# A change to a kernel

A Trainium2 kernel in raw Bass. Each change is traced through the code before it is run; then its result is given, and at the end why.

## The inputs

From the reference program:

~~~python
kernel_name = 'mk_seq_postln_d1_jaxref_r4_fa05a4'
~~~

The reference program's inputs, by name, type and shape:

~~~text
L0_attn_x: float32 [8, 1024, 256]
L0_attn_Wq: float32 [256, 256]
L0_attn_bq: float32 [256]
L0_attn_Wk: float32 [256, 256]
L0_attn_bk: float32 [256]
L0_attn_Wv: float32 [256, 256]
L0_attn_bv: float32 [256]
L0_attn_Wo: float32 [256, 256]
L0_attn_bo: float32 [256]
L0_ffn_router_w0: float32 [256, 32]
L0_ffn_wg0: float32 [32, 256, 128]
L0_ffn_wu0: float32 [32, 256, 128]
L0_ffn_wd0: float32 [32, 128, 256]
L0_ffn_router_w1: float32 [256, 32]
L0_ffn_wg1: float32 [32, 256, 128]
L0_ffn_wu1: float32 [32, 256, 128]
L0_ffn_wd1: float32 [32, 128, 256]
~~~

## The kernel

This version passes the check below. Parts that the changes do not touch are left out, as marked.

~~~python
import numpy as np
import math
import concourse.bass as bass
from concourse import mybir
from contextlib import ExitStack
F32, BF16, I32, U32 = mybir.dt.float32, mybir.dt.bfloat16, mybir.dt.int32, mybir.dt.uint32
F32R = mybir.dt.float32r
ALU, ACT, AX = mybir.AluOpType, mybir.ActivationFunctionType, mybir.AxisListType
P = 128
L, D, H, DH = 1024, 256, 16, 16
DC = D // P
G = 4
HALF = 512
KC = L // P
UPB = H // G
STEPS = (L // HALF) * KC
SPB = UPB * STEPS
LEAD = STEPS + 6
NPART, NTERM = 2, 3
Q_RUNS, K_RUNS = ((0, 0, 1), (1, 0, 2)), ((0, 0, 2), (2, 0, 1))
ROWS = NTERM * DH
# ... lines 22 to 24 left out
STACK_DMAS = 2 * (len(Q_RUNS) + len(K_RUNS))
FIRST_STACK_DMAS = 2 * NTERM * G
UNREAD = 19
NSTK = 3
NBR, NAR, NPR = 3, 2, 3
VW = DH + 1
PV_LAG = 2
TOP12 = -4096
EPS = 1e-5
NE, HID, NG, TOPK = 32, 128, 2, 2
# ... lines 35 to 42 left out
    at, out = 0, {}
# ... lines 44 to 55 left out
def schedule(nb):
    b_jobs, a_jobs = {}, {}
    put = lambda jobs, t, *job: jobs.setdefault(t, []).append(job)
    for b in range(nb):
# ... lines 60 to 71 stand in the diff
        for i in range(KC):
            put(a_jobs, at["O"] + i, "O", b, i)
        for i in range(KC // 2):
            put(b_jobs, at["T"] + i // at["rate"], "T", b, i)
            put(a_jobs, at["L"] + i // at["rate"], "L", b, i)
        put(a_jobs, at["R"], "R", b)
    put(a_jobs, chain_at(nb, nb - 2)["E"], "E")
    return b_jobs, a_jobs
# ... lines 80 to 87 stand in the diff
                  rank_sums=50, choices=52, table=53, E=55)
        rate = 2
# ... lines 90 to 99 stand in the diff
NSET = 7
SPILL = 3 * P
# ... lines 102 to 110 stand in the diff
NSP = 2 * NY
DEN_AT, NORM_AT, O_AT, SCALE_AT, T_AT, L_AT, TOP_AT, R_AT = 2, 10, 15, 26, 27, 31, 36, 44
OWNER_AT, LIST_AT, MARK_AT, STAGE_AT, W1_AT = (58, 94), (51, 80), 41, 33, 98
TABLE_STEPS, TABLE_RATE = 30, (6, 2)
FIRST_AT, LAST_AT, ADD_LAG = 9, 7, 4
AHEAD = 8
NGU, HT_LAG, DOWN_LAG = 3, 2, 3
# ... lines 118 to 126 left out
def program(nc, nb, dram, cols, width):
    b_jobs, a_jobs = schedule(nb)
# ... lines 129 to 139 left out
    b_no, a_no, nb_all, na_all = {}, {}, 0, 0
# ... lines 141 to 156 left out
    with ExitStack() as ctx:
        ps = lambda name, shape: ctx.enter_context(nc.psum_tensor(name, shape, F32))
        sem = lambda name: ctx.enter_context(nc.semaphore(name))
        class Region:
            def __init__(self, at, end):
                self.at, self.end = at, end
            def tensor(self, name, shape, dt=F32):
                t = nc.alloc_sbuf_tensor_at(name + "_sb", shape, dt, offset=self.at)
                self.at += -(-math.prod(shape[1:]) * (2 if dt == BF16 else 4) // 32) * 32
                assert self.at <= self.end, (name, self.at, self.end)
                return t
        kept = Region(SBUF_FROM, SBUF_TO)
        sb = kept.tensor
# ... lines 170 to 178 left out
        early_row = sb("early_row", [2, P], I32)
        WGU, WD, WE = NE * DC * 2 * HID, D, NE // WCHUNK
        w0_at = kept.at
        w1_at = w0_at + 4 * (WGU + (NE + WE) * WD) + 576
# ... lines 183 to 195 stand in the diff
        assert w0.at == w0_at + 4 * (WGU + WE * WD)
        q_stack[0], k_stack[0] = sb("q_stack0", [P, PAIRS_U, L]), sb("k_stack0", [P, PAIRS_U, L])
        o_feat, v_sb = [None] * 2, [None] * 2
        o_feat[0] = sb("o_feat0", [P, DC, L])
        v_sb[0] = sb("v_sb0", [P, KC * H * VW + DH])
        w1 = Region(w1_at, t_at)
        sb = w1.tensor
# ... lines 203 to 207 left out
        v_sb[1] = sb("v_sb1", [P, KC * H * VW + DH])
# ... lines 209 to 221 left out
        router = sb("router", [P, DC, NG * NE])
# ... lines 223 to 227 left out
        sb = attn.tensor
# ... lines 229 to 237 left out
        exps = shifted
# ... lines 239 to 245 stand in the diff
        ps_b = [ps(f"ps_b{i}", [P, HALF]) for i in range(NBR)]
        ps_o = ps("ps_o", [P, HALF])
# ... lines 248 to 257 left out
        def a_place(n):
            if n < a_lone:
# ... lines 260 to 265 stand in the diff
        s_set, s_ones = sem("constants_made"), sem("ones_made")
        s_bfill, s_bdrain = sem("b_filled"), sem("b_drained")
        s_afill, s_adrain = sem("a_filled"), sem("a_drained")
        s_pv, s_ocp = sem("pv_done"), sem("o_copied")
        s_den = sem("den_moved")
        s_oraw = sem("o_raw_out")
        s_swap, s_parts = sem("swapped_in"), sem("parts_out")
        s_pool, s_mask = sem("pool_step"), sem("upper_parts_made")
        s_stack = [sem(f"stack_in{i}") for i in range(NSTK)]
# ... lines 275 to 281 left out
        s_stage, s_marked = [sem(f"stage_in{i}") for i in range(2)], sem("stage_marked")
        s_list = [sem(f"rows_listed{i}") for i in range(2)]
        s_table, s_owner = sem("table_step"), sem("owners_made")
        consts = keep["consts"]
        last_use = lambda b: max(slot for slot, which, t in uses if which and t // KC == b)
        scale_at = lambda b: last_use(b) + ADD_LAG + 5
# ... lines 288 to 295 stand in the diff
            pool_order.append((SPB * b + (57 if b < nb - 1 else SPB), "bias_y", (b,)))
            if b < nb - 1:
                pool_order.append((SPB * (b + 1) + 11, "norm_o", (b,)))
                pool_order.append((chain_at(nb, b)["choose"], "choose", (b,)))
                pool_order.append((chain_at(nb, b)["rank_sums"], "rank_sums", (b,)))
                for t in range(KC):
                    pool_order.append((list_at(nb, b, t)[0], "list", (b, t)))
        pool_order.sort(key=lambda x: x[0])
# ... lines 304 to 310 stand in the diff
            if n == 0:
                eng.wait_ge(s_low, 2)
            else:
                eng.wait_ge(s_pool, split_done(n))
        listed_before = lambda b, t: 16 * (LISTS * (b * KC // 2 + (t // 2 if b < nb - 2 else 0)) + (TOPK * (t // 2) if b == nb - 2 else 0))
        stack_full = lambda u: 16 * (STACK_DMAS * (u // NSTK + 1) + (FIRST_STACK_DMAS - STACK_DMAS if u % NSTK == 0 else 0))
# ... lines 317 to 321 left out
                eng.wait_ge(s_swap, 16 * 2 * (2 * n + which - 1))
# ... lines 323 to 355 stand in the diff
                f, swapped, part = feat[which], swapped_of(0, 0, which), parts[which]
                for h in range(2):
                    half = slice(h * HALF, (h + 1) * HALF)
                    vec.wait_ge(s_bdrain, b_no["QK"[which], 0, 0, 2 * h + 1] + 1)
# ... lines 360 to 444 left out
        def attention_sync(sp):
            sp.dma_start(bias[:], dram["bias"][:]).then_inc(s_wq, 16)
            sp.dma_start(w_q[:], dram["w_q"][:]).then_inc(s_wq, 16)
            first_x(sp, 1)
            first_x(sp, 3)
            for dst, src in ((trig[:], "trig"), (consts[:], "consts"), (w_v[:], "w_v"), (w_o[:], "w_o"), (bo_row[:], "bo_row"),
# ... lines 451 to 457 stand in the diff
                    wait_split(sp, b * DC + c - 1)
                for lo, hi in ((0, P // 2), (P // 2, 0)):
                    sp.dma_start(swapped_of(b, c, which)[lo:lo + P // 2, :], feat[which][hi:hi + P // 2, :]).then_inc(s_swap, 16)
            def first_swap():
                for which in range(2):
                    for h in range(2):
                        half = slice(h * HALF, (h + 1) * HALF)
                        sp.wait_ge(s_bdrain, b_no["QK"[which], 0, 0, 2 * h + 1] + 1)
                        for lo, hi in ((0, P // 2), (P // 2, 0)):
                            sp.dma_start(swapped_of(0, 0, which)[lo:lo + P // 2, half],
                                         feat[which][hi:hi + P // 2, half]).then_inc(s_first_swap[which][h], 16)
# ... lines 469 to 478 stand in the diff
                first_part(sp, 0, 0, slice(6, 8))
# ... lines 480 to 482 left out
            def stack(u):
# ... lines 484 to 489 left out
                for stk, which, runs in ((q_stack, 0, Q_RUNS), (k_stack, 1, K_RUNS)):
                    src = dram["parts"][b * DC + c, which].rearrange("t (r j) l -> (t r) j l", j=2 * G)
# ... lines 492 to 517 left out
            def blank(i):
# ... lines 519 to 522 left out
                if at == 0:
                    spill = dram["rows"][g][NE * region(nb):, :].rearrange("(e r) w -> r e w", e=2)
# ... lines 525 to 533 stand in the diff
                    sp.wait_ge(s_bfill, b_no[("T", b - 1, KC // 2 - 1)] + 1)
# ... lines 535 to 541 left out
            def stage_in(b, t):
# ... lines 543 to 545 left out
                    sp.wait_ge(s_list[t % 2], listed_before(b, t))
# ... lines 547 to 553 stand in the diff
                    sp.wait_ge(s_bfill, b_no[("S", STEPS * (n_units - 2) - 1, heads_of(STEPS * (n_units - 2) - 1)[-1])] + 1)
                load_gate_up(sp, c)
            def first_down(c):
                if c < 4:
                    sp.wait_ge(s_bfill, b_no[("S", STEPS * (n_units - 1) - 1, heads_of(STEPS * (n_units - 1) - 1)[-1])] + 1)
# ... lines 559 to 569 left out
            for b in range(nb):
                for c in range(DC):
# ... lines 572 to 579 left out
                    for g in (2 * c, 2 * c + 1):
# ... lines 581 to 583 left out
                        else:
                            turns.append((t + 12, 0, first_stack, ()))
                turns.append((SPB * b + 54, 4, residual, (b,)))
                if b + 1 < nb:
# ... lines 588 to 594 stand in the diff
            for u in range(n_units):
                turns.append((STEPS * u - 3, 2, max_row, (u,)))
                if u + 1 < n_units:
                    turns.append((STEPS * (u + 1) + 2, 3, o_out, (sp, u)))
# ... lines 599 to 607 left out
        def attention_gpsimd(pool):
# ... lines 609 to 621 left out
            for _, name, args in pool_order:
                if name == "split" and args == (0, 0):
                    wait_split(pool, 0)
# ... lines 625 to 632 stand in the diff
                    pool.tensor_tensor(y[:, :, :], y[:, :, :], bo_row[:, :].unsqueeze(1).to_broadcast([P, KC, D]),
                                       ALU.add).then_inc(s_pool, 1)
                elif name == "norm_o":
# ... lines 636 to 654 left out
        def attention_scalar(act):
# ... lines 656 to 660 left out
            def arrived():
                filled[0] += 1
                act.wait_ge(s_bfill, filled[0])
# ... lines 664 to 686 stand in the diff
                if u:
                    act.wait_ge(s_mrow, 16 * 2 * NPART * u)
                act.activation(max_rows[:, :], src[0:G * KC * NPART, 0:P], ACT.Copy).then_inc(s_bdrain, 1)
            first_x(act, 0)
            first_x(act, 2)
            act.dma_start(w_k[:], dram["w_k"][:]).then_inc(s_wk, 16)
            for t in range(first, steps_end):
# ... lines 694 to 710 left out
                for name, *args in b_jobs.get(t, []):
# ... lines 712 to 715 left out
                    elif name == "T":
                        columns(*args)
                    else:
# ... lines 719 to 725 stand in the diff
                            act.activation(y[:, a, :], y[:, a, :], ACT.Identity, bias=shift[:, a:a + 1],
                                           scale=rstd[:, a:a + 1]).then_inc(s_scaled, 1)
                    if t == at["exp"]:
                        act.wait_ge(s_top, TOP_STEPS * (b + 1))
                        act.activation(exps[:, :], shifted[:, :], ACT.Exp).then_inc(s_eexp, 1)
        def attention_tensor(pe):
            b_next, a_next = [0], [0]
            def b_tile():
                n = b_next[0]
                b_next[0] += 1
                bank, b_last, a_last = b_place(n)
                if a_last is not None:
                    pe.wait_ge(s_adrain, a_last + 1)
                elif b_last >= 0:
                    pe.wait_ge(s_bdrain, b_last + 1)
                return bank
            def a_tile():
                n = a_next[0]
                a_next[0] += 1
                bank, last = a_place(n)
# ... lines 746 to 756 stand in the diff
                    pe.wait_ge(s_wk, 16)
                w = (w_q, w_k)[which]
                for dc in range(DC):
# ... lines 760 to 773 stand in the diff
                pe.wait_ge(s_scaled, KC * (b + 1))
                for a in range(2):
                    for dc in range(DC):
                        at = (a * DC + dc) * P
                        ins = pe.transpose(out[:, at:at + P], y[:, 2 * i + a, dc * P:(dc + 1) * P], con("ident"))
                ins.then_inc(s_bfill, 1)
# ... lines 780 to 786 left out
            def project_out(b, i):
                out = a_tile()
                pe.wait_ge(s_pool, norm_o_done(b))
                for c in range(DC):
                    ins = pe.matmul(out[:, 0, 0:D], o_feat[b % 2][:, c, i * P:(i + 1) * P], w_o[:, c, :],
                                    start=c == 0, stop=c == DC - 1)
                ins.then_inc(s_afill, 1)
            def route(b, i):
                out = a_tile()
# ... lines 796 to 802 stand in the diff
                out = a_tile()
                pe.wait_ge(s_route, ROUTE_STEPS * (b + 1))
                for half, lhs in enumerate((ones_bf, tri_bf)):
                    for kk in range(TOPK):
                        ins = pe.matmul(out[:, half, :], lhs[:, :], hot[kk][:, :, :, :].rearrange("p g t e -> p (g t e)"),
# ... lines 808 to 825 left out
            def score(ta, side, kh, out):
# ... lines 827 to 831 left out
                ins = pe.matmul(out[:, kh, :], q_stack[u % NSTK][lo:lo + ROWS, jj, qt * P:(qt + 1) * P].bitcast(F32R),
                                k_stack[u % NSTK][lo:lo + ROWS, jj, kh * HALF:(kh + 1) * HALF].bitcast(F32R),
                                start=True, stop=True)
                if kh == 1:
                    ins.then_inc(s_afill, 1)
            def pv(t, lo, hi):
                u, s = divmod(t, STEPS)
                b, g = divmod(u, UPB)
                kc = s % KC
# ... lines 841 to 847 stand in the diff
                for j in range(G):
                    at = (kc * H + g * G + j) * VW
                    ins = pe.matmul(ps_o[32 * j:32 * j + 32, lo:hi], v[:, at:at + 32], probs[t % NPR][:, j, lo:hi],
                                    start=kc == 0, stop=kc == KC - 1)
                if hi == HALF:
                    ins.then_inc(s_pv, 1)
            for t in range(first, steps_end):
# ... lines 855 to 858 left out
                for k in range(2):
# ... lines 860 to 865 left out
                    if 0 <= t - PV_LAG < n_steps:
                        if in_a and 0 < (t - PV_LAG) % KC < KC - 1 and not b_jobs.get(t) and not a_jobs.get(t):
                            pv(t - PV_LAG, k * HALF // 2, (k + 1) * HALF // 2)
# ... lines 869 to 876 stand in the diff
                        columns(*args)
                    else:
                        maxima_rows(*args)
# ... lines 880 to 890 left out
        def attention_vector(vec):
# ... lines 892 to 910 left out
            def take_early():
                src = arrived()
                vec.tensor_copy(early_row[:, :], src[0:2, 0, 0:P]).then_inc(s_adrain, 1)
            def split_max(u):
                vec.wait_ge(s_adrain, a_no[("A", STEPS * (u + 1) - 1)] + 2)
                if u:
                    vec.wait_ge(s_bfill, b_no[("M", u - 1)] + 1)
                vec.tensor_scalar(max_parts[:, :, 0, :].bitcast(I32), maxima[u % 2][:, :, :].bitcast(I32), TOP12, None,
                                  ALU.bitwise_and).then_inc(s_max, 1)
                vec.wait_ge(s_max, MAX_STEPS * u + 1)
# ... lines 921 to 933 stand in the diff
                    vec.wait_ge(s_adrain, a_no[("O", b, i)] + 1)
                    vec.bn_stats(stats[:, i, :], y[:, i, :]).then_inc(s_norm, 1)
                    yield 5
                vec.wait_ge(s_norm, at + KC)
                for i in range(KC):
                    vec.bn_aggr(mean_var[:, i, :], stats[:, i, :]).then_inc(s_norm, 1)
                    yield 1
                vec.wait_ge(s_norm, at + 2 * KC)
                yield from inverse_root(vec, s_norm, at + 2 * KC, mean_var[:, :, 1], rstd, half_var, newton)
                vec.wait_ge(s_norm, at + 2 * KC + 12)
                vec.scalar_tensor_tensor(shift[:, :], mean_var[:, :, 0], -1.0, rstd[:, :], ALU.mult, ALU.mult).then_inc(s_norm, 1)
                yield 1
            def top2(b):
                n = KC * NG
                at = TOP_STEPS * b
# ... lines 949 to 959 stand in the diff
                vec.tensor_tensor(shifted[:, n * NE:], top_val[:, :, 1], top_val[:, :, 0], ALU.subtract).then_inc(s_top, 1)
                yield 1
            def route(b):
                n = KC * NG
                at = ROUTE_STEPS * b
                vec.wait_ge(s_eexp, b + 1)
                vec.tensor_reduce(denom[:, :], exps[:, 0:n * NE].rearrange("p (a e) -> p a e", e=NE), AX.X, ALU.add).then_inc(s_route, 1)
                yield 6
                vec.wait_ge(s_route, at + 1)
                vec.reciprocal(denom[:, :], denom[:, :]).then_inc(s_route, 1)
                yield 1
            def marks(b):
                half = slice(b % 2 * KC, (b % 2 + 1) * KC)
                vec.wait_ge(s_route, ROUTE_STEPS * b + 6)
                for kk in range(TOPK):
                    vec.tensor_tensor(hot[kk][:, :, :, :],
                                      con("iota")[:, 0:NE].unsqueeze(1).unsqueeze(1).to_broadcast([P, NG, KC, NE]),
                                      keep["expert"][:, kk, :, half].unsqueeze(3).to_broadcast([P, NG, KC, NE]),
                                      ALU.is_equal).then_inc(s_route, 1)
                    yield 6
            def ranks(b):
                at = RANK_STEPS * b
                vec.wait_ge(s_rank, at + 1)
                vec.wait_ge(s_adrain, a_no[("R", b)] + 1)
                vec.tensor_tensor_scan(incl[:, :], scan_bf[:, :], totals[:, :], 0.0, ALU.mult, ALU.add).then_inc(s_rank, 1)
                yield 6
# ... lines 986 to 989 left out
            def ranks_of_choices(b):
                at = RANK_STEPS * b
                half = slice(b % 2 * KC, (b % 2 + 1) * KC)
                rr = rank_of[:, :].rearrange("p (g t e) -> p g t e", g=NG, t=KC)
                ii = incl[:, :].rearrange("p (g t e) -> p g t e", g=NG, t=KC)
                vec.wait_ge(s_rank, at + 8)
                vec.tensor_reduce(keep["rank"][:, 0, :, half], ii, AX.X, ALU.add).then_inc(s_rank, 1)
                yield 6
                vec.tensor_reduce(keep["rank"][:, 1, :, half], rr, AX.X, ALU.add).then_inc(s_rank, 1)
                yield 6
                vec.wait_ge(s_rank, at + 10)
                if b >= 2:
                    for i in range(2):
                        vec.wait_ge(s_list[i], 16 * LISTS * KC // 2 * (b - 1))
                vec.scalar_tensor_tensor(listed[:, :, :, half], keep["expert"][:, :, :, half], float(region(nb)),
                                         keep["rank"][:, :, :, half], ALU.mult, ALU.add).then_inc(s_rank, 1)
# ... lines 1006 to 1041 stand in the diff
            by_batch = [keep["tag"][:, kk, :, 0].rearrange("p (b t) -> p b t", t=KC) for kk in range(TOPK)]
            for kk in range(TOPK):
# ... lines 1044 to 1075 left out
        sb = tiles.tensor
# ... lines 1077 to 1206 left out
        ps_h, ps_y, ps_id = ps_b[0], [ps_b[1], ps_o], ps_o
# ... lines 1208 to 1453 left out
        def finish_scalar(act):
# ... lines 1455 to 1467 left out
            def rows_out(m):
# ... lines 1469 to 1473 left out
                act.activation(y_rows[m % NY][:, :], y_bank(m)[:, 0:D], ACT.Copy).then_inc(s_yr, 1)
            def drains():
# ... lines 1476 to 1482 stand in the diff
                    yield DEN_AT + 3 + i
                    spread_inverse(act, b, range(4 * i + 1, 4 * i + 4, 2))
                for i in range(2):
                    yield SCALE_AT + i
                    act.wait_ge(s_norm, NORM_STEPS * nb)
                    for a in range(4 * i, 4 * i + 4):
                        act.activation(y[:, a, :], y[:, a, :], ACT.Identity, bias=shift[:, a:a + 1],
                                       scale=rstd[:, a:a + 1]).then_inc(s_scaled, 1)
# ... lines 1491 to 1523 left out
        def finish_tensor(pe):
# ... lines 1525 to 1568 left out
            def project_out(i):
                pe.wait_ge(s_norm2, 2 * DC)
                for c in range(DC):
                    ins = pe.matmul(ps_id[:, 0:D], o_feat[b % 2][:, c, i * P:(i + 1) * P], w_o[:, c, :],
                                    start=c == 0, stop=c == DC - 1)
                ins.then_inc(s_cfill, 1)
            def transpose_x1(i):
                pe.wait_ge(s_scaled, KC * b + 2 * (i + 1))
                for a in range(2):
                    for dc in range(DC):
                        at = (a * DC + dc) * P
                        ins = pe.transpose(ps_id[:, at:at + P], y[:, 2 * i + a, dc * P:(dc + 1) * P], con("ident"))
                ins.then_inc(s_cfill, 1)
# ... lines 1582 to 1588 stand in the diff
                pe.wait_ge(s_route, ROUTE_STEPS * nb)
                for kk in range(TOPK):
                    ins = pe.matmul(ps_id[:, :], (ones_bf, tri_bf)[i][:, :], hot[kk][:, :, :, :].rearrange("p g t e -> p (g t e)"),
                                    start=kk == 0, stop=kk == TOPK - 1)
                ins.then_inc(s_cfill, 1)
# ... lines 1594 to 1596 left out
            def cuts(g):
                pe.wait_ge(s_cuts, 3 * g + 3)
                for h in range(2):
                    ins = pe.matmul(ps_id[:, h * P:(h + 1) * P], ones[:, :], cuts_in[h][:, :], start=True, stop=True)
# ... lines 1601 to 1929 left out
    put = lambda name, v: out.__setitem__((slice(None), slice(cols[name][0], cols[name][0] + cols[name][1])), v)
# ... lines 1931 to 1965 left out
def build(nc, nb, a):
    tokens = nb * L
    cols, width = const_layout(nb)
    dram = dict(a)
    dram["parts"] = nc.dram_tensor("parts_dram", [nb * DC, 2, NPART, P, L], F32, kind="Internal").ap()
    dram["den"] = nc.dram_tensor("den_dram", [nb, H, L], F32, kind="Internal").ap()
    dram["inv"] = nc.dram_tensor("inv_dram", [nb, H, L], F32, kind="Internal").ap()
    dram["x1"] = nc.dram_tensor("x1_dram", [tokens, D], F32, kind="Internal").ap()
    dram["rows"] = [nc.dram_tensor(f"rows_dram{g}", [list_rows(nb), ROW], F32, kind="Internal").ap() for g in range(NG)]
    dram["y"] = [nc.dram_tensor(f"y_dram{g}", [tokens * TOPK + n_tiles(tokens) * P, D], F32, kind="Internal").ap() for g in range(NG)]
# ... lines 1976 to 1980 left out
    nb = arrays["x"].shape[0]
    nc = bacc.Bacc("TRN2", target_bir_lowering=False, num_devices=1)
    args = {name: nc.dram_tensor(name, v.shape, mybir.dt.from_np(v.dtype), kind="ExternalInput").ap()
            for name, v in arrays.items()}
# ... lines 1985 to 1987 left out
~~~

## The check

Each version is built for the chip and then run in the instruction-level simulator with its race detector on. The run must end, and the outputs must be finite and agree with the reference within bounds. A version can fail by a data race, a semaphore race, a deadlock, NaN or inf, wrong values, a read of memory that it has not written, or a refusal by the build. The simulator fills memory that was never written with NaN and refuses most reads of bytes that still belong to an earlier tile. The race detector takes semaphore waits and drains, with what follows from them, as order. Queue order serves between TensorE's matmuls and transposes, except in the row-tile case below; on another engine it does not order a compute instruction's write after an earlier compute instruction's read, whatever the distance. It also counts as data races, when nothing orders them, two engines on one PSUM bank and 32-partition quadrant, reads included; two matmuls from different row tiles of one tiling mode into one bank and quadrant; and two Pool instructions in which different Q7 cores both read or both write the same 16 partitions, the cores being counted from each operand's start partition. A wait on an engine's compute instruction covers its earlier compute instructions. Most reads of SBUF or PSUM bytes last written under another tensor's name are refused, padding included.

## Change 1, to the kernel above

~~~diff
--- before.py
+++ after.py
@@ -60,12 +60,22 @@
         start, end = SPB * b, SPB * (b + 1)
         for u in range(UPB):
             put(b_jobs, start + STEPS * u - 4, "M", UPB * b + u)
-        for c, at in enumerate((start - 56, start - 33 if b else start - 21)):
-            for q in range(QUARTERS):
-                put(b_jobs, at + q, "Q", b, c, q)
-                put(b_jobs, at + QUARTERS + q, "K", b, c, q)
-        for i in range(KC):
-            put(b_jobs, start - 7 + i, "V", b, i)
+        if b == 0:
+            for c, at in enumerate((start - 56, start - 21)):
+                for q in range(QUARTERS):
+                    put(b_jobs, at + q, "Q", b, c, q)
+                    put(b_jobs, at + QUARTERS + q, "K", b, c, q)
+            for i in range(KC):
+                put(b_jobs, start - 7 + i, "V", b, i)
+        else:
+            for c in range(DC):
+                for h in range(2):
+                    at = start + PHASE_AT[2 * c + h]
+                    put(b_jobs, at, "Q", b, c, h)
+                    put(b_jobs, at + 2, "K", b, c, h)
+                    if c == 1:
+                        for i, v in enumerate(V_AT[h]):
+                            put(b_jobs, start + v, "V", b, 2 * h + i)
         if b == nb - 1:
             continue
         at = chain_at(nb, b)
@@ -80,8 +90,8 @@
 def chain_at(nb, b):
     end = SPB * (b + 1)
     if b < nb - 2:
-        at = dict(O=22, norm=23, scale=39, T=48, L=50, x1=48, top2=57, exp=67, route=73, choose=74, marks=75, R=78, ranks=79,
-                  rank_sums=80, choices=86)
+        at = dict(O=22, norm=23, scale=40, T=44, L=46, x1=44, top2=50, exp=73, route=74, choose=75, marks=76, R=79, ranks=80,
+                  rank_sums=81, choices=87)
         rate = 1
     else:
         at = dict(O=22, norm=23, scale=38, T=40, L=41, x1=40, top2=43, exp=45, route=46, choose=46, marks=47, R=48, ranks=49,
@@ -90,10 +100,11 @@
     return dict({name: end + t for name, t in at.items()}, rate=rate)
 def list_at(nb, b, t):
     if b < nb - 3:
-        return SPB * (b + 2) + (27 if t < KC - 2 else 38) + LISTS * t, 1
+        return SPB * (b + 2) + (28 if t < KC - 2 else 38) + LISTS * t, 1
     if b == nb - 3:
-        return SPB * (b + 2) + 26 + LISTS * t // 2, 2
+        return SPB * (b + 2) + 28 + LISTS * t // 2, 2
     return SPB * (b + 1) + 54 + t, 2
+PRODUCTS = ((0, 0), (0, 1), (1, 0))
 BLANK = 4
 TAG = 1 + 2
 ROW = D + TAG
@@ -102,9 +113,14 @@
 LISTS = NG * TOPK
 QUARTERS = 4
 QUARTER = L // QUARTERS
+pieces = lambda b: 2 if b else QUARTERS
+v_jobs = lambda b: KC // 2 if b else KC
 HEADS, LONE_HEADS = (0, 2, 1, 3), (0, 1, 2, 3)
 MAX_STEPS, NORM_STEPS, TOP_STEPS, ROUTE_STEPS, RANK_STEPS = 2, 2 * KC + 13, 2 * KC * NG + 2, 8, 11
-SPLIT_STEPS = 8
+SPLIT_STEPS = 10
+PHASES = 4
+PHASE_AT, V_AT = (-57, -48, -28, -15), ((-24, -22), (-6, -2))
+X_AT, X_SPLIT_AT = (-65.5, -54, -45, -21), (-61, -51, -37, -18)
 SPILL_STEPS = 5
 LAST_RANK_STEPS = 13
 NXG, NXT, NY, NBK = 10, 3, 6, 4
@@ -183,13 +199,18 @@
         t_at = w1_at + 4 * WGU
         w0 = Region(w0_at, w1_at)
         sb = w0.tensor
+        rounded = Region(w0.at, w0.at + 4 * (2 * DC * HALF + 3 * DC * D))
         x_t = sb("x_t", [P, DC, L])
-        w_q, w_k, w_v = (sb(n, [P, DC, D]) for n in ("w_q", "w_k", "w_v"))
+        x_in = x_t[:, :, :].rearrange("p c l -> p (c l)")[:, DC * HALF:].rearrange("p (c l) -> p c l", c=DC)
+        w_qkv = sb("w_qkv", [P, 3, DC, D])
+        w_q, w_k, w_v = (w_qkv[:, i] for i in range(3))
+        x_parts, w_lower = rounded.tensor("x_parts", [P, 2, DC, HALF], F32R), rounded.tensor("w_lower", [P, 3, DC, D], F32R)
         trig = sb("trig", [P, 2, L])
-        feat_qk = sb("feat_qk", [P, 2, L])
-        feat = [feat_qk[:, i, :] for i in range(2)]
         swapped_tile = sb("swapped", [P, L])
         parts = [sb(f"parts_{n}", [P, NPART, L]) for n in "qk"]
+        feat = [parts[i][:, 1, :] for i in range(2)]
+        w_upper = sb("w_upper", [P, 3, DC, D], F32R)
+        w0.at += 4 * DC * D
         q_stack, k_stack = [None] * NSTK, [None] * NSTK
         q_stack[2], k_stack[2] = sb("q_stack2", [P, PAIRS_U, L]), sb("k_stack2", [P, PAIRS_U, L])
         w_o = sb("w_o", [P, DC, D])
@@ -239,7 +260,15 @@
         rank_of = logits[:, :, :].rearrange("p a e -> p (a e)")
         tri = o_den[:, 0, 0:P]
         x1_cols = lambda x: x.rearrange("p (t c q) -> p t c q", c=DC, q=P)
-        x1_of = lambda b: x1_cols(parts[0][:, :, :].rearrange("p n l -> p (n l)") if b < nb - 2 else v_sb[b % 2][:, 0:KC * D])
+        def x1_of(b, t):
+            if b < nb - 2:
+                return x1_cols(parts[t // (KC // 2)][:, 0, :])[:, t % (KC // 2)]
+            return x1_cols(v_sb[b % 2][:, 0:KC * D])[:, t]
+        def x1_pair(b, i):
+            if b < nb - 2:
+                at = 2 * i % (KC // 2)
+                return x1_cols(parts[2 * i // (KC // 2)][:, 0, :])[:, at:at + 2]
+            return x1_cols(v_sb[b % 2][:, 0:KC * D])[:, 2 * i:2 * i + 2]
         first_k_swapped = y[:, 0:L // D, :].rearrange("p t d -> p (t d)")
         swapped_of = lambda b, c, which: first_k_swapped if (b, c, which) == (0, 0, 1) else swapped_tile[:, :]
         ps_a = [ps(f"ps_a{i}", [P, 2, HALF]) for i in range(NAR)]
@@ -260,6 +289,7 @@
                 return ps_a[n % NAR], n - NAR
             return ps_a[1], n - 1 if n > a_lone else max(a for a in range(a_lone) if a % NAR == 1)
         s_par, s_xt, s_y = sem("parameters_in"), sem("x_t_in"), sem("y_in")
+        s_xupper, s_xlower, s_wparts = sem("x_upper_made"), sem("x_lower_made"), sem("w_parts_made")
         s_wq, s_wk, s_quarter = sem("w_q_and_bias_in"), sem("w_k_in"), [sem(f"first_x_t_in{q}") for q in range(QUARTERS)]
         s_turn, s_low = sem("first_rotation_step"), sem("first_lower_made")
         s_first_swap = [[sem(f"first_swapped_in_{n}{h}") for h in range(2)] for n in "qk"]
@@ -288,8 +318,13 @@
         out_at = lambda b: scale_at(b) + KC // 2 + 1
         con = lambda name: consts[:, cols[name][0]:cols[name][0] + cols[name][1]]
         pool_no = {}
-        k_step = lambda b, c: SPB * b + (-48, -16)[c]
-        pool_order = []
+        k_step = lambda b, c: SPB * b + ((-45, -12) if b else (-48, -16))[c]
+        x_no = lambda b, phase: PHASES * (b - 1) + phase
+        x_used = lambda b, phase: (b_no[("K", b, 0, phase)] if phase < 2 else b_no[("V", b, 2 * phase - 3)]) + 1
+        pool_order = [(1, "w_parts", ())]
+        for b in range(1, nb):
+            for phase in range(PHASES):
+                pool_order.append((max(SPB * b + X_SPLIT_AT[phase], 3), "x_parts", (b, phase)))
         for b in range(nb):
             for c in range(DC):
                 pool_order.append((k_step(b, c), "split", (b, c)))
@@ -304,7 +339,8 @@
         count = 0
         for _, name, args in pool_order:
             pool_no[(name, args)] = count
-            count += {"split": SPLIT_STEPS if args != (0, 0) else 0, "bias_y": 1, "norm_o": 2 * DC, "choose": 0, "rank_sums": 0, "list": 0}[name]
+            count += {"split": SPLIT_STEPS if args != (0, 0) else 0, "bias_y": 1, "norm_o": 2 * DC, "choose": 0, "rank_sums": 0, "list": 0,
+                      "x_parts": 0, "w_parts": 0}[name]
         norm_o_done = lambda b: pool_no[("norm_o", (b,))] + 2 * DC
         split_done = lambda n: pool_no[("split", divmod(n, DC))] + SPLIT_STEPS
         def wait_split(eng, n):
@@ -323,33 +359,36 @@
         def rotate(eng, b, c, which):
             at = pool_no[("split", (b, c))] + 3 * which
             f = feat[which]
-            eng.wait_ge(s_bdrain, b_no[("QK"[which], b, c, QUARTERS - 1)] + 1)
+            eng.wait_ge(s_bdrain, b_no[("QK"[which], b, c, pieces(b) - 1)] + 1)
             wait_swapped(eng, b, c, which)
             swapped = swapped_of(b, c, which)
             eng.tensor_tensor(f[:, :], f[:, :], trig[:, 0, :], ALU.mult).then_inc(s_pool, 1)
             eng.tensor_tensor(swapped, swapped, trig[:, 1, :], ALU.mult).then_inc(s_pool, 1)
             eng.wait_ge(s_pool, at + 2)
             eng.tensor_tensor(f[:, :], f[:, :], swapped, ALU.add).then_inc(s_pool, 1)
-        def lower(eng, b, c, which):
+        def part(eng, b, c, which):
             n = b * DC + c
-            eng.wait_ge(s_mask, 2 * n + which + 1)
-            if n:
-                eng.wait_ge(s_parts, 16 * 2 * n)
+            at = pool_no[("split", (b, c))] + 6 + 2 * which
+            if which == 0 and c == 1 and b >= 2:
+                eng.wait_ge(s_afill, a_no[("L", b - 2, KC // 2 - 1)] + 1)
+            eng.wait_ge(s_parts, 16 * 2 * n)
             if n == 1:
                 eng.wait_ge(s_stack[0], stack_full(0))
-            eng.tensor_tensor(parts[which][:, 1, :], feat[which][:, :], parts[which][:, 0, :],
-                              ALU.subtract).then_inc(s_pool, 1)
-        def upper(vec, b, c, which):
-            n = b * DC + c
-            vec.wait_ge(s_pool, pool_no[("split", (b, c))] + 3 * (which + 1))
-            if which == 0 and c == 1 and b >= 2:
-                vec.wait_ge(s_afill, a_no[("L", b - 2, KC // 2 - 1)] + 1)
-            if n:
-                vec.wait_ge(s_parts, 16 * 2 * n)
-            if n == 1:
-                vec.wait_ge(s_stack[0], stack_full(0))
-            vec.tensor_scalar(parts[which][:, 0, :].bitcast(I32), feat[which][:, :].bitcast(I32), TOP12, None,
-                              ALU.bitwise_and).then_inc(s_mask, 1)
+            eng.wait_ge(s_pool, at)
+            eng.tensor_copy(parts[which][:, 0, :].bitcast(F32R), feat[which]).then_inc(s_pool, 1)
+            eng.wait_ge(s_pool, at + 1)
+            eng.tensor_tensor(feat[which], feat[which], parts[which][:, 0, :], ALU.subtract).then_inc(s_pool, 1)
+        def x_split(eng, b, phase):
+            n = x_no(b, phase)
+            eng.wait_ge(s_xt, 16 * (n + 1))
+            eng.tensor_copy(x_parts[:, 0], x_in).then_inc(s_xupper, 1)
+            eng.wait_ge(s_xupper, n + 1)
+            eng.tensor_tensor(x_parts[:, 1], x_in, x_parts[:, 0].bitcast(F32), ALU.subtract).then_inc(s_xlower, 1)
+        def w_split(eng):
+            eng.wait_ge(s_bfill, max(b_no[("K", 0, 1, QUARTERS - 1)], b_no[("V", 0, KC - 1)]) + 1)
+            eng.tensor_copy(w_upper[:, :, :, :], w_qkv[:, :, :, :]).then_inc(s_wparts, 1)
+            eng.wait_ge(s_wparts, 1)
+            eng.tensor_tensor(w_lower[:, :, :, :], w_qkv[:, :, :, :], w_upper[:, :, :, :].bitcast(F32), ALU.subtract).then_inc(s_wparts, 1)
         def first_split(vec):
             steps = 0
             for which in range(2):
@@ -451,7 +490,7 @@
                              (router[:], "router"), (tri, "tri")):
                 sp.dma_start(dst, dram[src][:]).then_inc(s_par, 16)
             def swap(b, c, which):
-                sp.wait_ge(s_bdrain, b_no[("QK"[which], b, c, QUARTERS - 1)] + 1)
+                sp.wait_ge(s_bdrain, b_no[("QK"[which], b, c, pieces(b) - 1)] + 1)
                 if which == 1:
                     sp.wait_ge(s_pool, pool_no[("split", (b, c))] + 3)
                 else:
@@ -469,10 +508,10 @@
             def parts_out(b, c, which):
                 if (b, c) == (0, 0):
                     wait_split(sp, 0)
+                    sp.wait_ge(s_mask, 2)
                     sp.wait_ge(s_stack[0], stack_full(0))
                 else:
-                    sp.wait_ge(s_pool, pool_no[("split", (b, c))] + 7 + which)
-                sp.wait_ge(s_mask, 2 * (b * DC + c) + which + 1)
+                    sp.wait_ge(s_pool, pool_no[("split", (b, c))] + 6 + 2 * (which + 1))
                 sp.dma_start(dram["parts"][b * DC + c, which].rearrange("t p l -> p t l"),
                              parts[which][:, :, :]).then_inc(s_parts, 16)
             def first_stack():
@@ -525,9 +564,15 @@
                     sp.dma_start(spill[0:P], blank_row[:, :].unsqueeze(1).to_broadcast([P, 2, ROW])).then_inc(s_blank, 16)
                 sp.dma_start(rows[0:P, at:at + BLANK, :], blank_row[:, :].unsqueeze(1).to_broadcast([P, BLANK, ROW])
                              ).then_inc(s_blank, 16)
-            def next_x(b):
-                sp.wait_ge(s_bfill, max(b_no[("K", b - 1, 1, QUARTERS - 1)], b_no[("V", b - 1, KC - 1)]) + 1)
-                sp.dma_start(x_t[:, :, :], dram["x_t"][b]).then_inc(s_xt, 16)
+            def next_x(b, phase):
+                h = phase % 2
+                if (b, phase) == (1, 0):
+                    sp.wait_ge(s_bfill, max(b_no[("K", 0, 1, QUARTERS - 1)], b_no[("V", 0, KC - 1)]) + 1)
+                elif phase == 0:
+                    sp.wait_ge(s_bfill, x_used(b - 1, PHASES - 1))
+                else:
+                    sp.wait_ge(s_bfill, x_used(b, phase - 1))
+                sp.dma_start(x_in, dram["x_t"][b, :, :, h * HALF:(h + 1) * HALF]).then_inc(s_xt, 16)
             def residual(b):
                 if b:
                     sp.wait_ge(s_x1, 16 * b)
@@ -547,7 +592,7 @@
                 sp.dma_start(stage[t % 2][:, :, 0:D], dram["x1"][m * P:(m + 1) * P, :].unsqueeze(1).to_broadcast([P, TOPK, D])
                              ).then_inc(s_stage[t % 2], 16)
             def first_gate_up(c):
-                sp.wait_ge(s_bfill, b_no[("V", nb - 1, KC - 1)] + 1)
+                sp.wait_ge(s_bfill, b_no[("V", nb - 1, KC // 2 - 1)] + 1)
                 sp.wait_ge(s_pool, split_done(nb * DC - 1))
                 sp.wait_ge(s_parts, 16 * 2 * nb * DC)
                 if c >= 6:
@@ -588,7 +633,8 @@
                     turns.append((SPB * (b + 1) + 3, 4, den_in, (b,)))
                     turns.append((SPB * (b + 1) + 9, 4, den_out, (b,)))
                     turns.append((chain_at(nb, b)["x1"], 5, x1_out, (b,)))
-                    turns.append((SPB * b + 3, 6, next_x, (b + 1,)))
+                    for phase in range(PHASES):
+                        turns.append((max(SPB * (b + 1) + X_AT[phase], 0.5), 6, next_x, (b + 1, phase)))
                     for t in range(KC):
                         at, rate = list_at(nb, b, t)
                         turns.append((at - 1.5 * LISTS / rate, 7, stage_in, (b, t)))
@@ -625,8 +671,12 @@
                 elif name == "split":
                     rotate(pool, *args, 0)
                     rotate(pool, *args, 1)
-                    lower(pool, *args, 0)
-                    lower(pool, *args, 1)
+                    part(pool, *args, 0)
+                    part(pool, *args, 1)
+                elif name == "x_parts":
+                    x_split(pool, *args)
+                elif name == "w_parts":
+                    w_split(pool)
                 elif name == "bias_y":
                     b, = args
                     pool.wait_ge(s_y, 16 * (b + 1))
@@ -664,23 +714,27 @@
                 return b_place(filled[0] - 1)[0]
             def features(which, b, c, q):
                 src = arrived()
+                n = L // pieces(b)
                 if q == 0 and (b, c) != (0, 0):
-                    wait_split(act, b * DC + c - 1)
-                act.activation(feat[which][:, q * QUARTER:(q + 1) * QUARTER], src[:, 0:QUARTER], ACT.Identity,
+                    act.wait_ge(s_parts, 16 * 2 * (b * DC + c))
+                    if (b, c) == (0, 1):
+                        act.wait_ge(s_stack[0], stack_full(0))
+                act.activation(feat[which][:, q * n:(q + 1) * n], src[:, 0:n], ACT.Identity,
                                bias=bias[:, which, c:c + 1]).then_inc(s_bdrain, 1)
             def values(b, i):
                 src = arrived()
                 if b >= 2:
                     act.wait_ge(s_pv, SPB * (b - 1))
-                act.activation(v_sb[b % 2][:, i * H * VW:(i + 1) * H * VW].rearrange("p (h d) -> p h d", d=VW)[:, :, 0:DH],
-                               src[:, 0:D].rearrange("p (h d) -> p h d", d=DH), ACT.Copy).then_inc(s_bdrain, 1)
+                n = KC // v_jobs(b)
+                act.activation(v_sb[b % 2][:, n * i * H * VW:n * (i + 1) * H * VW].rearrange("p (h d) -> p h d", d=VW)[:, :, 0:DH],
+                               src[:, 0:n * D].rearrange("p (h d) -> p h d", d=DH), ACT.Copy).then_inc(s_bdrain, 1)
             def columns(b, i):
                 src = arrived()
                 if b < nb - 2:
                     act.wait_ge(s_parts, 16 * 2 * ((b + 2) * DC + 1))
                 else:
                     act.wait_ge(s_pv, SPB * (b + 1))
-                act.activation(x1_of(b)[:, 2 * i:2 * i + 2, :, :], src[:, :].rearrange("p (a b c) -> p a b c", a=2, b=DC),
+                act.activation(x1_pair(b, i), src[:, :].rearrange("p (a b c) -> p a b c", a=2, b=DC),
                                ACT.Copy).then_inc(s_bdrain, 1)
             def maxima_rows(u):
                 src = arrived()
@@ -719,7 +773,7 @@
                         maxima_rows(*args)
                 for b in range(nb - 1):
                     at = chain_at(nb, b)
-                    i, n = t - at["scale"], 1 if at["rate"] == 1 else 4
+                    i, n = t - at["scale"], 2 if at["rate"] == 1 else 4
                     if 0 <= i < KC // n:
                         act.wait_ge(s_norm, NORM_STEPS * (b + 1))
                         for a in range(n * i, n * i + n):
@@ -746,11 +800,9 @@
                 if last >= 0:
                     pe.wait_ge(s_adrain, last + 1)
                 return bank
-            def features(which, b, c, q):
+            def first_features(which, c, q):
                 out = b_tile()
-                if b:
-                    pe.wait_ge(s_xt, 16 * b)
-                elif c == 0 and which == 0:
+                if c == 0 and which == 0:
                     pe.wait_ge(s_wq, 16 * 2)
                     pe.wait_ge(s_quarter[q], 16)
                 elif c == 0 and q == 0:
@@ -760,14 +812,31 @@
                     ins = pe.matmul(out[:, 0:QUARTER], w[:, dc, c * P:(c + 1) * P], x_t[:, dc, q * QUARTER:(q + 1) * QUARTER],
                                     start=dc == 0, stop=dc == DC - 1)
                 ins.then_inc(s_bfill, 1)
-            def values(b, i):
+            def first_values(i):
                 out = b_tile()
-                if (b, i) == (0, 0):
+                if i == 0:
                     pe.wait_ge(s_ones, 2 * NSTK + 3)
                     pe.wait_ge(s_par, 16 * 7)
                 for dc in range(DC):
                     ins = pe.matmul(out[:, 0:D], x_t[:, dc, i * P:(i + 1) * P], w_v[:, dc, :],
                                     start=dc == 0, stop=dc == DC - 1)
+                ins.then_inc(s_bfill, 1)
+            def features(which, b, c, h):
+                out = b_tile()
+                pe.wait_ge(s_wparts, 2)
+                pe.wait_ge(s_xlower, x_no(b, 2 * c + h) + 1)
+                for n, (dc, w, x) in enumerate((dc, w, x) for dc in range(DC) for w, x in PRODUCTS):
+                    ins = pe.matmul(out[:, :], (w_upper, w_lower)[w][:, which, dc, c * P:(c + 1) * P],
+                                    x_parts[:, x, dc, :], start=n == 0, stop=n == DC * len(PRODUCTS) - 1)
+                ins.then_inc(s_bfill, 1)
+            def values(b, i):
+                out = b_tile()
+                pe.wait_ge(s_xlower, x_no(b, 2 + i // 2) + 1)
+                for a in range(2):
+                    at = (2 * i + a) % (KC // 2) * P
+                    for n, (dc, w, x) in enumerate((dc, w, x) for dc in range(DC) for w, x in PRODUCTS):
+                        ins = pe.matmul(out[:, a * D:(a + 1) * D], x_parts[:, x, dc, at:at + P],
+                                        (w_upper, w_lower)[w][:, 2, dc, :], start=n == 0, stop=n == DC * len(PRODUCTS) - 1)
                 ins.then_inc(s_bfill, 1)
             def columns(b, i):
                 out = b_tile()
@@ -796,7 +865,7 @@
                 pe.wait_ge(s_bdrain, b_no[("T", b, i)] + 1)
                 for a in range(2):
                     for dc in range(DC):
-                        ins = pe.matmul(out[:, 0, a * NG * NE:(a + 1) * NG * NE], x1_of(b)[:, 2 * i + a, dc, :], router[:, dc, :],
+                        ins = pe.matmul(out[:, 0, a * NG * NE:(a + 1) * NG * NE], x1_of(b, 2 * i + a)[:, dc, :], router[:, dc, :],
                                         start=dc == 0, stop=dc == DC - 1)
                 ins.then_inc(s_afill, 1)
             def count(b):
@@ -841,7 +910,7 @@
                 if lo == 0:
                     pe.wait_ge(s_bdrain, b_no[("S", t, heads_of(t)[-1])] + 1)
                     if t % SPB == 0:
-                        pe.wait_ge(s_bdrain, b_no[("V", b, KC - 1)] + 1)
+                        pe.wait_ge(s_bdrain, b_no[("V", b, v_jobs(b) - 1)] + 1)
                     if kc == 0 and t:
                         pe.wait_ge(s_ocp, t // KC)
                 v = v_sb[b % 2]
@@ -869,8 +938,12 @@
                         elif k == 0:
                             pv(t - PV_LAG, 0, HALF)
                 for name, *args in b_jobs.get(t, []):
-                    if name in ("Q", "K"):
+                    if name in ("Q", "K") and args[0] == 0:
+                        first_features("QK".index(name), *args[1:])
+                    elif name in ("Q", "K"):
                         features("QK".index(name), *args)
+                    elif name == "V" and args[0] == 0:
+                        first_values(args[1])
                     elif name == "V":
                         values(*args)
                     elif name == "T":
@@ -921,13 +994,10 @@
                 vec.tensor_tensor(max_parts[:, :, 1, :], maxima[u % 2][:, :, :], max_parts[:, :, 0, :],
                                   ALU.subtract).then_inc(s_max, 1)
                 yield 2
-            def split_upper(b, c, which):
-                upper(vec, b, c, which)
-                yield 4
             def recip(b):
                 vec.wait_ge(s_den, 16 * ((2 + H) * b + 1))
                 vec.reciprocal(den[:, :], den[:, :]).then_inc(s_recip, 1)
-                yield 6
+                yield 11
             def norm(b):
                 at = NORM_STEPS * b
                 for i in range(KC):
@@ -949,11 +1019,11 @@
                 vec.wait_ge(s_adrain, a_no[("L", b, KC // 2 - 1)] + 1)
                 for i in range(n):
                     vec.max(top_val[:, i, :], logits[:, i, :]).then_inc(s_top, 1)
-                    yield 1
+                    yield 2
                 vec.wait_ge(s_top, at + n)
                 for i in range(n):
                     vec.max_index(top_idx[:, i, :], top_val[:, i, :], logits[:, i, :]).then_inc(s_top, 1)
-                    yield 1
+                    yield 3
                 vec.tensor_tensor(shifted[:, 0:n * NE].rearrange("p (a e) -> p a e", e=NE), logits[:, :, :],
                                   top_val[:, :, 0:1].to_broadcast([P, n, NE]), ALU.subtract).then_inc(s_top, 1)
                 yield 6
@@ -1006,36 +1076,36 @@
                 yield 1
             chores = [(STEPS * u - 6, 0, split_max(u)) for u in range(n_units)]
             for b in range(nb):
-                for c in range(DC):
-                    if b or c:
-                        at = k_step(b, c) + (8 + c if b else 10)
-                        chores += [(at, 0, split_upper(b, c, 0)), (at + 3, 0, split_upper(b, c, 1))]
                 end = SPB * (b + 1)
                 if b < nb - 1:
                     at = chain_at(nb, b)
-                    chores += [(end + 8, 1, recip(b)), (at["norm"], 2, norm(b)), (at["top2"], 3, top2(b)), (at["route"], 4, route(b)),
+                    chores += [(end + 8, 0, recip(b)), (at["norm"], 2, norm(b)), (at["top2"], 3, top2(b)), (at["route"], 4, route(b)),
                                (at["marks"], 4, marks(b)), (at["ranks"], 5, ranks(b)), (at["choices"], 6, ranks_of_choices(b))]
             chores.append((chain_at(nb, nb - 2)["table"], 7, early_table()))
+            room = [0]
             def between(t):
                 held = [name for name, *_ in b_jobs.get(t, []) + a_jobs.get(t, [])]
                 if t + LEAD >= n_steps:
-                    room = 1 << 30
+                    room[0] = 1 << 30
                 elif t >= SPB * (nb - 1):
-                    room = 4
+                    room[0] = min(room[0], 0) + 6
                 elif "O" in held:
-                    room = 5
+                    room[0] = min(room[0], 0) + 6
+                elif any(name in held for name in "QKV"):
+                    room[0] = min(room[0], 0) + 14
                 else:
-                    room = 7 if any(name in held for name in "QKV") else 0
+                    room[0] = min(room[0], 0) + (5 if "T" in held else 2)
                 while True:
-                    ready = [x for x in chores if x[0] <= t and (room > 0 or x[1] == 0)]
+                    ready = [x for x in chores if x[0] <= t and (room[0] > 0 or x[1] == 0)]
                     if not ready:
                         break
                     chore = min(ready, key=lambda x: (x[1] != 0, x[0]))
                     cost = next(chore[2], None)
                     if cost is None:
+                        print('CH',chore[2].__name__,chore[0],t)
                         chores.remove(chore)
                     else:
-                        room -= cost
+                        room[0] -= cost
             vec.wait_ge(s_par, 16 * 7)
             first_split(vec)
             vec.memset(keep["counts"][:, 0, :, :], float(P)).then_inc(s_set, 1)
@@ -1476,7 +1546,7 @@
                 for i in range(KC // 2):
                     yield T_AT + i + 1
                     act.wait_ge(s_cfill, c_no[("T", i)] + 1)
-                    act.activation(x1_of(b)[:, 2 * i:2 * i + 2, :, :], ps_id[:, :].rearrange("p (a b c) -> p a b c", a=2, b=DC),
+                    act.activation(x1_pair(b, i), ps_id[:, :].rearrange("p (a b c) -> p a b c", a=2, b=DC),
                                    ACT.Copy).then_inc(s_cdrain, 1)
             def chain():
                 for i in range(4):
@@ -1582,7 +1652,7 @@
             def route(i):
                 for a in range(2):
                     for dc in range(DC):
-                        ins = pe.matmul(ps_id[:, a * NG * NE:(a + 1) * NG * NE], x1_of(b)[:, 2 * i + a, dc, :], router[:, dc, :],
+                        ins = pe.matmul(ps_id[:, a * NG * NE:(a + 1) * NG * NE], x1_of(b, 2 * i + a)[:, dc, :], router[:, dc, :],
                                         start=dc == 0, stop=dc == DC - 1)
                 ins.then_inc(s_cfill, 1)
             def count(i):
~~~

### Trace

1. Hunks in order.
- `schedule`: b ≥ 1 gets half-length Q/K jobs at `PHASE_AT` and double V jobs at `V_AT`.
- `chain_at`/`list_at`: batches below nb-2 get scale=40, T=44, top2=50, exp=73, route=74, choose=75, marks=76, R=79, ranks=80, choices=87.
- Constants: `SPLIT_STEPS` 10, phase tables, `PRODUCTS`.
- SBUF: `x_parts` and `w_lower` lie over `x_t` and `w_qkv`; `feat` moves into `parts[:,1]`; `w_upper` is new.
- `x1_of`/`x1_pair` use the upper halves of both `parts`. New semaphores `s_xupper`, `s_xlower`, `s_wparts`.
- Pool: `part`, `x_split`, `w_split`. SP: `swap`, `parts_out`, four `next_x` per batch, `first_gate_up`.
- ACT: `features`, `values`, `columns`, scale pairs. PE: three-product `features` and `values`, `route`, the `pv` wait.
- Vector: `split_upper` is gone, costs change, `room` becomes a carried debt, and a build-time print appears. The finish part uses the x1 helpers.

2. Do the overlays destroy an input? `x_t` is 2·1024·4 = 8192 B; `x_parts` is 2·2·512·4 = 8192 B at the same start. `x_in` is bytes 4096..8191, exactly `x_parts[:,1]`. The subtraction is elementwise in place, reading the name `x_t` (written by the DMA) and writing `x_parts`. `w_lower` covers bytes 8192..14335, exactly `w_qkv`. `w_upper` 6144 B plus 2048 B skipped replaces `feat_qk`'s 8192 B, so the following address assertion holds.

3. Can `next_x` overwrite parts still in use? Phase 1 waits for K(b,0,0), phase 2 for K(b,0,1), phase 3 for V(b,1), and the next batch's phase 0 for V(b-1,3). Each is the last PE reader of its phase. For (1,0) the wait is for batch 0's last K and V. PE waited on `s_xlower`, Pool on `s_xt`, so increments of `s_xt` come one DMA at a time. `x_split` waits `16*(n+1)`, then `s_xupper`. Ordered.

4. Are `parts` safe now that they hold `feat`? ACT waits `s_parts` for all earlier splits, plus `s_stack[0]` at (0,1). In `part`, the base is +6 or +8, copy gives +1, the subtraction waits for that and gives +2: 10 steps in all. `parts_out` waits +8 or +10. Closed.

5. Does x1 collide with the splits? `columns(b)` waits for `(b+2)*DC+1` pairs out, so both upper halves are free. `part(b+2,1,0)` waits for the last L(b); which=1 follows on Pool behind that wait. ACT's write of `feat` touches the lower halves only. This closes too.

6. PSUM and shapes. A half feature is 512 fp32, one bank. `values` runs group a=0 to its end before a=1 starts, so the Trainium skill page "PSUM — Partial Sum Buffer" on two groups open in one bank is not touched. The V copy is 32 heads × 16 on both sides. How F32R output rounds is not stated by the Trainium skill; it stays an open precision question.

7. Removing vector work and giving debt changes when chores are issued. SPB = 4·16 = 64. Take a batch b with b+3 ≤ nb-1 and E = 64(b+1). Allowances: 14 at Q/K/V steps, 6 at O, 5 at T, otherwise 2, each added to `min(room,0)`. Q/K fall at E+49, 51, 71, 73, 80, 82; V at E+58 and E+62. Does top2 end before ACT's exp at E+73?
- E+50..57 allow 2, 14 and six times 2: 14 `max` at cost 2.
- E+58: 14, less 2 for `split_max`, the other two `max`, then three `max_index` at cost 3, room -1.
- E+59..70: index count 4, 4, 5, 10, 10, 11, 12, 12, 13, 14, 14, 15, room -1.
- E+71: -1+14 = 13, the last index, then 6, then 1. top2 is complete.
The exp wait on `s_top` is met.

8. Next, do the marks come before PE's R at E+79? PE there does `pe.wait_ge(s_route, ROUTE_STEPS * (b + 1))`, all 8 steps: two from `route`, two from `marks`, which itself waits for 6. By hand:
- E+72: 2, `recip(b+1)` has priority 0 and costs 11, room -9.
- E+73: -9+14 = 5; nothing is ready, since route starts at 74.
- E+74: 0+2; `split_max` (16u-6 = 74) takes 2, room 0. `route` needs room > 0.
- E+75: 2; the reduction costs 6, room -4.
- E+76: -2. E+77: 0.
- E+78: 2; the reciprocal costs 1, room 1; the first `hot` costs 6, room -5.
- E+79: -3; nothing.
- E+80: -3+14 = 11; the second `hot` is issued only here.

9. Does something at E+75..79 raise the allowance? Batch b+3's Q/K are at E+71, 73, 80, 82; its V is far later. E+76 holds only M, E+79 only R; O and T are not in the range. All five steps get 2. The second `hot` therefore comes in `between(E+80)`, one step behind the PE job that needs it.

10. Can the vector engine reach `between(E+80)` while PE stands at R(E+79)? PE issues step E+79's scores, then this R job, and no A tile of step E+80 before it. A tiles and a_jobs tiles share one ring and one `s_afill`/`s_adrain` count, drained on the vector engine in order (`take_early` shows the `arrived` and `s_adrain` form there). The R tile, numbered by `a_no[("R", b)]`, is in front of the tiles of E+80. The drain loop and the exact place of the `between` call are left out. With its drain before the next step's chores, the vector waits for R's fill, PE waits for `s_route` 8, and the eighth increment is behind the vector's wait: a cycle.

11. Would the older numbers have done this? With 7 at each quarter Q/K step (E+72..79), `route` was issued at 73 and the marks at 75 and 76, ahead of R at 78. For b = nb-3 the new branch of 6 gives 72: -5, 73: 1, 74: reduction, 75: reciprocal, 76 and 77: both marks, ahead of 79. For nb-2, `t + LEAD >= n_steps` opens the room without limit. Only the earlier batches, with allowance 2, are late.

12. Weighing. Overlays, `parts`, x1 placement and phases close by printed waits. The late second mark is arithmetic on printed lines and the same on every run, provided nb ≥ 4; the hidden drain loop is the remaining doubt. PE and vector are expected to wait on each other in the first batch's routing, before any output is complete. Forecast: a deadlock.

Verdict before the run: it deadlocks (chance of passing: 24 in 100).

### Result

The version deadlocked.

~~~text
DeadlockException: Deadlock detected!
simulate(): machine quiescent with 26 timeline(s) still parked — deadlock:
  core 0 I-11957: parked on SemWait { wait: SyncWait { sync_type: semaphore, id: 120, ant_name: Some("b_filled"), wait_mode: sem_ge_imm, wait_value: Some(641), wait_reg: None }, receive_overhead_ns: 4 }
  core 0 I-23997: parked on SemWait { wait: SyncWait { sync_type: semaphore, id: 141, ant_name: Some("route_step"), wait_mode: sem_ge_imm, wait_value: Some(8), wait_reg: None }, receive_overhead_ns: 29 }
  core 0 I-47135: parked on SemWait { wait: SyncWait { sync_type: semaphore, id: 122, ant_name: Some("a_filled"), wait_mode: sem_ge_imm, wait_value: Some(345), wait_reg: None }, receive_overhead_ns: 7 }
[cut]
~~~

## Trying a fix

Steps 8 to 10 found it: `route_step` 8 is PE's wait in R of batch 0, and `a_filled` 345 is likely that tile's fill (332+8+4+1). Both marks must be issued before E+79; making `route` and `marks` priority 0 frees them from room. The message is cut.

~~~diff
--- before.py
+++ after.py
@@ -1080,6 +1080,6 @@
                 if b < nb - 1:
                     at = chain_at(nb, b)
-                    chores += [(end + 8, 0, recip(b)), (at["norm"], 2, norm(b)), (at["top2"], 3, top2(b)), (at["route"], 4, route(b)),
-                               (at["marks"], 4, marks(b)), (at["ranks"], 5, ranks(b)), (at["choices"], 6, ranks_of_choices(b))]
+                    chores += [(end + 8, 0, recip(b)), (at["norm"], 2, norm(b)), (at["top2"], 3, top2(b)), (at["route"], 0, route(b)),
+                               (at["marks"], 0, marks(b)), (at["ranks"], 5, ranks(b)), (at["choices"], 6, ranks_of_choices(b))]
             chores.append((chain_at(nb, nb - 2)["table"], 7, early_table()))
             room = [0]
~~~

`route` is now issued whole at E+74 and both marks at E+76, three steps before R. Their debt is repaid by E+80, where room is again 5 for `ranks`. `top2` ends by E+71, and for batch nb-2 the open room ends it at its own step, so the earlier wait for the exponentials is met. Pool's `choose` at E+75 stands ahead of `norm_o`. A fault later in the run, or precision of the rounded products, may still show. Chance of passing: 77 in 100.

The patched version passed the check.

The run confirms that issuing `route` and `marks` at priority 0 ends the cycle; it was not run on a chip. The patch cures the fault and keeps all of the change's phases. It gives up the pacing of those four Vector instructions: at E+76 both marks go out together whatever the debt. `ranks` and `ranks_of_choices` still depend on `room`. The "345" reading and the limit "before E+79" rest on the left-out drain loop.

## Why change 1 failed

The rule comes from the code: on engines that issue in order, an increment that another engine awaits before it fills a tile has to stand ahead of the first engine's wait for that fill. Before the change, the fixed room of 7 at each quarter Q/K step, with no debt carried over, placed both marks ahead of R. A chip would hang too, since the instruction order is fixed in the program.

The trace in hindsight. The forecast was right. Steps 8 to 10 decided it, and their room values recount exactly. Step 11 is false in one figure: "the marks at 75 and 76". In the older code a Q/K step gave 7, the first `hot` cost 6 and left 1, which is above 0, so both marks went out at end+75; its conclusion stands. Step 10 rested on the left-out drain loop; the parked waits and the passing run of the patched version bear its order out, and the wait value 8 shows the first batch. Step 6's doubt about F32R rounding was not settled by the deadlock; the patched version, which keeps those products, settles it for the simulator's check.

To carry over. When a change alters the allowances or costs that place one engine's instructions among ordered drains, recount the step at which each increment is issued and compare it with the step whose tile another engine fills only after waiting for that increment.
